# A change to a kernel

A Trainium2 kernel in raw Bass for eight cores. Each change is traced through the code before it is run; then its result is given, and at the end why.

## The inputs

From the reference program:

~~~python
kernel_name = 'mk_prb_d1_jaxref_1024_a08d0b'
def setup_inputs(seed: int = 0):
    np.random.seed(seed)
    _w = jnp.asarray
    def _L0_attn_setup():
        import jax, jax.numpy as jnp
        import numpy as np
        NUM_HEADS = 16
        PAD_ID = 0.0
        key = jax.random.key(seed)
        ks = jax.random.split(key, 9)
        B, T, C = (2, 2048, 1024)
        x = jax.random.normal(ks[0], (B, T, C), dtype=jnp.float32)
        lim = (6.0 / (C + C)) ** 0.5
        def w(k):
            return jax.random.uniform(k, (C, C), dtype=jnp.float32, minval=-lim, maxval=lim)
        def b(k):
            return jax.random.uniform(k, (C,), dtype=jnp.float32)
        return {'x': x, 'wq_w': w(ks[1]), 'wq_b': b(ks[2]), 'wk_w': w(ks[3]), 'wk_b': b(ks[4]), 'wv_w': w(ks[5]), 'wv_b': b(ks[6]), 'wo_w': w(ks[7]), 'wo_b': b(ks[8])}
    _L0_attn_in = _L0_attn_setup()
    def _L0_ffn_setup():
        import jax, jax.numpy as jnp
        import numpy as np
        B, S, D_MODEL, D_HIDDEN = (4, 2048, 1024, 4096)
        def act_quant(x):
            scale = 127.0 / jnp.clip(jnp.max(jnp.abs(x), axis=-1, keepdims=True), 1e-05)
            return jnp.clip(jnp.round(x * scale), -128, 127) / scale
        def weight_quant(w):
            scale = 1.0 / jnp.clip(jnp.mean(jnp.abs(w)), 1e-05)
            return jnp.clip(jnp.round(w * scale), -1, 1) / scale
        def bit_linear(x, w):
            xq = x + jax.lax.stop_gradient(act_quant(x) - x)
            wq = w + jax.lax.stop_gradient(weight_quant(w) - w)
            return jnp.einsum('bsd,hd->bsh', xq, wq)
        def depthwise_conv1d(x_bcl, w, b):
            y = jax.lax.conv_general_dilated(x_bcl, w, window_strides=(1,), padding=[(1, 1)], dimension_numbers=('NCH', 'OIH', 'NCH'), feature_group_count=x_bcl.shape[1])
            return y + b[None, :, None]
        key = jax.random.key(seed)
        ks = jax.random.split(key, 5)
        lim1 = 1.0 / np.sqrt(D_MODEL)
        lim2 = 1.0 / np.sqrt(D_HIDDEN)
        limc = 1.0 / np.sqrt(3.0)
        return {'x': jax.random.normal(ks[0], (B, S, D_MODEL), dtype=jnp.float32), 'w1': jax.random.uniform(ks[1], (D_HIDDEN, D_MODEL), jnp.float32, -lim1, lim1), 'conv_w': jax.random.uniform(ks[2], (D_HIDDEN, 1, 3), jnp.float32, -limc, limc), 'conv_b': jax.random.uniform(ks[3], (D_HIDDEN,), jnp.float32, -limc, limc), 'w2': jax.random.uniform(ks[4], (D_MODEL, D_HIDDEN), jnp.float32, -lim2, lim2)}
    _L0_ffn_in = _L0_ffn_setup()
    _d = {
        "L0_attn_x": _L0_attn_in["x"],
        "L0_attn_wq_w": _L0_attn_in["wq_w"],
        "L0_attn_wq_b": _L0_attn_in["wq_b"],
        "L0_attn_wk_w": _L0_attn_in["wk_w"],
        "L0_attn_wk_b": _L0_attn_in["wk_b"],
        "L0_attn_wv_w": _L0_attn_in["wv_w"],
        "L0_attn_wv_b": _L0_attn_in["wv_b"],
        "L0_attn_wo_w": _L0_attn_in["wo_w"],
        "L0_attn_wo_b": _L0_attn_in["wo_b"],
        "L0_ffn_w1": _L0_ffn_in["w1"],
        "L0_ffn_conv_w": _L0_ffn_in["conv_w"],
        "L0_ffn_conv_b": _L0_ffn_in["conv_b"],
        "L0_ffn_w2": _L0_ffn_in["w2"],
    }
    _x0 = _d["L0_attn_x"]
    _d["L0_attn_x"] = jax.random.normal(jax.random.fold_in(jax.random.key(seed), 1), (8, 2048, 1024), dtype=_x0.dtype)
    del _x0
    return _d
~~~

## The kernel

This version passes the check below. Parts that the changes do not touch are left out, as marked.

~~~python
import numpy as np
import ml_dtypes
from contextlib import ExitStack
import concourse.bass as bass
import concourse.mybir as mybir
from concourse.bass_utils import run_bass_kernel_spmd
from concourse.alu_op_type import AluOpType as OP
F32 = mybir.dt.float32
BF16 = mybir.dt.bfloat16
FP8 = mybir.dt.float8e4
I32 = mybir.dt.int32
RSEED = float(0x5F3759DF)
AF = mybir.ActivationFunctionType
AX = mybir.AxisListType.X
T, C, H, DH, DF = 2048, 1024, 16, 64, 4096
NT = T // 128
NCH = C // 128
NJC = DF // 128
NHP = H // 2
QB = 512
NQB = T // QB
TBS = 512
NTB = T // TBS
M32 = 12582912.0
M64 = 6755399441055744.0
EPS = 1e-5
# ... lines 27 to 29 left out
NP = 5
NB1 = 4
def _build():
    nc = bass.Bass("TRN2", target_bir_lowering=False)
    def din(name, shape, dt=F32):
        return nc.dram_tensor(name, list(shape), dt, kind="ExternalInput").ap()
# ... lines 36 to 45 left out
    out_d = nc.dram_tensor("out", [T, C], F32, kind="ExternalOutput").ap()
    w1q_d = nc.dram_tensor("w1q_stage", [NJC // 2, 128, 2048], FP8, kind="Internal").ap()
    w2q_d = nc.dram_tensor("w2q_stage", [NJC // 2, 128, 2048], FP8, kind="Internal").ap()
    res_d = nc.dram_tensor("res_stage", [T, C], F32, kind="Internal").ap()
    st = ExitStack()
    E = st.enter_context
    semn, cnt = {}, {}
    def sem(name):
        if name not in semn:
            semn[name] = E(nc.semaphore(name))
            cnt[name] = 0
        return semn[name]
    def inc(name, by=1):
        sem(name); cnt[name] += by
        return cnt[name]
    def val(name):
        sem(name); return cnt[name]
    identf = E(nc.sbuf_tensor("identf_s", [128, 128], F32))
    identb = E(nc.sbuf_tensor("identb_s", [128, 128], BF16))
    ones128 = E(nc.sbuf_tensor("ones128_s", [128, 128], F32))
    bqc = E(nc.sbuf_tensor("bqc", [128, 8], F32))
    bkc = E(nc.sbuf_tensor("bkc", [128, 8], F32))
    bvc = E(nc.sbuf_tensor("bvc", [128, 8], F32))
    cws = E(nc.sbuf_tensor("cws", [128, 96], F32))
    cwe = E(nc.sbuf_tensor("cwe_s", [128, 192], F32))
    cbc = E(nc.sbuf_tensor("cbc", [128, 32], F32))
    meff = E(nc.sbuf_tensor("meff", [128, 1], F32))
    meffneg = E(nc.sbuf_tensor("meffneg", [128, 1], F32))
    keep = E(nc.sbuf_tensor("keep", [128, 16], F32))
    negm = E(nc.sbuf_tensor("negm", [128, 16], F32))
    rstd = E(nc.sbuf_tensor("rstd", [128, 16], F32))
    nmr = E(nc.sbuf_tensor("nmr", [128, 16], F32))
    mvar = E(nc.sbuf_tensor("mvar", [128, 2 * 16], F32))
    mvv = mvar.ap().rearrange("p (t k) -> p t k", k=2)
    ln_w = E(nc.sbuf_tensor("ln_w", [128, 4 * 2], F32))
    shc = E(nc.sbuf_tensor("shc", [128, 16], F32))
    bst = E(nc.sbuf_tensor("bst", [128, 2 * 12], F32))
    wsum = E(nc.sbuf_tensor("wsum", [128, 2 * 32], F32))
    sw = E(nc.sbuf_tensor("sw", [128, 2], F32))
    mw = E(nc.sbuf_tensor("mw", [128, 2], F32))
    tiny = E(nc.sbuf_tensor("tiny", [128, 16], F32))
    mx4 = E(nc.sbuf_tensor("mx4", [128, 4], F32))
    rc4 = E(nc.sbuf_tensor("rc4", [128, 4], F32))
    rden = E(nc.sbuf_tensor("rden", [128, 8], F32))
    xqT = E(nc.sbuf_tensor("xqT", [128, NCH * 2048], BF16))
    xqTv = xqT.ap().rearrange("p (c t) -> p c t", c=NCH)
    att = ExitStack()
    A = att.enter_context
    xnT = A(nc.sbuf_tensor("xnT", [128, NCH * 2048], BF16))
    xnTv = xnT.ap().rearrange("p (c t) -> p c t", c=NCH)
    wv_sb = A(nc.sbuf_tensor("wv_sb", [128, 2 * 4096], BF16))
    wqk = A(nc.sbuf_tensor("wqk", [128, 4 * 1024], BF16))
    g_xh = nc.sbuf_tensor("xhead", [128, 8 * 1024], F32); xh = g_xh.__enter__()
    g_xh.__exit__(None, None, None)
    ctx = A(nc.sbuf_tensor("ctx", [128, NCH * 2048], BF16))
    ctxv = ctx.ap().rearrange("p (c t) -> p c t", c=NCH)
    strm = A(nc.sbuf_tensor("strm", [128, 4 * 1024], F32))
    g_z8 = nc.sbuf_tensor("z8", [128, 4 * 1024], FP8); z8 = g_z8.__enter__()
    g_z8.__exit__(None, None, None)
    qbuf = A(nc.sbuf_tensor("qbuf", [128, 2 * 1024], BF16))
    kT = A(nc.sbuf_tensor("kroll", [128, 2 * 2048], BF16))
    kTv = kT.ap().rearrange("p (s t) -> p s t", s=2)
    qz = A(nc.sbuf_tensor("qz", [128, 4 * 1024], BF16))
    v_sb = A(nc.sbuf_tensor("v_sb", [128, NT * H * 65], BF16))
    v_v = v_sb.ap().rearrange("p (t h d) -> p t h d", t=NT, h=H)
    probs = A(nc.sbuf_tensor("probs", [128, NP * 1024], BF16))
    cn = A(nc.sbuf_tensor("cn", [128, 2 * 512], BF16))
    cnv = cn.ap().rearrange("p (s q d) -> p s q d", s=2, q=4)
    psV = A(nc.psum_tensor("psV", [128, 1024], F32))
    psQ = A(nc.psum_tensor("psQ", [128, 1024], F32))
    psS = A(nc.psum_tensor("psS", [128, 2048], F32))
    blk = E(nc.Block())
    def on(engname, fn):
        getattr(blk, engname)(fn)
    def w_src(ch):
        if ch < W1CH:
            r, h = ch // 4, ch % 4
            return w1_d[r * 128:(r + 1) * 128, h * 1024:(h + 1) * 1024]
        return w2_d[(ch - W1CH) * 128:(ch - W1CH + 1) * 128, :]
    NW = W1CH + W2CH
    NIT = NHP * NQB
    NSTEP = NIT * NT
    HS = NT - 5
# ... lines 129 to 153 left out
    for kind, n in strm_items:
        for part in range(parts[kind]):
# ... lines 156 to 158 left out
            if kind == "x" and part == 3:
                ready_x[n] = i
            if kind == "m" and part == 0:
                ready_m = i
        acc += weight[kind]
# ... lines 164 to 170 left out
    for it in range(NIT):
# ... lines 172 to 176 left out
        if it < NIT - 2:
            big.insert(1 if it >= 4 else 0, ("q", it + 2, 0))
        for m, job in enumerate(big):
            due[job] = max(HS + 1, s0 + (0, 4, 8, 10)[m])
# ... lines 181 to 187 left out
    kinds = ["v", "v"]
    cur, nxt = None, 0
    credit = 0.0
    for step in range(HS, NSTEP):
        cap = cap_full if step < 25 * NT else cap_less
        credit = min(credit + cap[step % NT], 4.0)
        while credit > 0.3:
            if cur is None:
                ready = [jb for jb in wait_list if due[jb] <= step]
                if not ready or step < ends[-2] + evac_steps[kinds[-2]]:
                    break
                small = [jb for jb in ready if jb[0] in "txm"]
                cur, nxt = (small or ready)[0], 0
                wait_list.remove(cur)
            step_pieces[step].append((cur, nxt))
            credit -= piece_cost[cur[0]]
            nxt += 1
            if nxt == n_pieces[cur[0]]:
                ends.append(step)
                kinds.append(cur[0])
                cur = None
    assert cur is None and not wait_list, (cur, wait_list)
    first_z = min(i for i in range(NSTEP) for e in step_strm[i] if e[0] == "z")
    done_at = {jb: step for step in range(NSTEP) for jb, p in step_pieces[step]}
    assert done_at[("m", 0, 0)] < first_z and done_at[("x", NT - 1, 1)] < first_z
    assert all(done_at[("q", it, 0)] < it * NT - 2 for it in range(2, NIT))
    assert all(done_at[("k", hp, b)] < hp * 64 + 4 * b - 2 for hp in range(1, NHP) for b in range(4))
    assert all(done_at[("v", ti, q)] < q * 128 + ti - 1 for q in range(1, 4) for ti in range(NT))
    last_piece = {k: n - 1 for k, n in n_pieces.items()}
    step_jobs = {i: [j for j, p in step_pieces[i] if p == last_piece[j[0]]] for i in range(NSTEP)}
# ... lines 218 to 221 left out
    NJOB = len(jobs)
    J_QKV = max(n for n, j in enumerate(jobs) if j[0] in "kqv") + 1
    J_X = max(n for n, j in enumerate(jobs) if j[0] == "x") + 1
# ... lines 225 to 228 left out
    def slot(j):
        n = jidx[j] % 2
        return psQ[:, n * 512:(n + 1) * 512]
    loads = [e for e in strm_items if e[0] in "wxz"]
    lidx = {e: n for n, e in enumerate(loads)}
    def strm_slot(e):
        b = lidx[e] % 4
        return strm[:, b * 1024:(b + 1) * 1024]
    def a_sync(q):
# ... lines 238 to 243 left out
        def z_store(ch):
# ... lines 245 to 247 left out
            if ch < W1CH:
# ... lines 249 to 251 left out
                src = src.rearrange("p (j m) -> p j m", j=4)
            else:
                m = ch - W1CH
                dst = w2q_d[m // 2, :, (m % 2) * 1024:(m % 2 + 1) * 1024]
            q.dma_start(out=dst, in_=src).then_inc(sem(f"wqst{b}"), 16)
        for n, (kind, m) in enumerate(loads):
            b = n % 4
            if n >= 4:
                q.wait_ge(sem("sm_done"), n - 3)
            src = x_d[m * 128:(m + 1) * 128, :] if kind == "x" else w_src(m)
            q.dma_start(out=strm[:, b * 1024:(b + 1) * 1024],
                        in_=src).then_inc(sem(f"sm_l{b}"), 16)
            if n >= 4 and loads[n - 4][0] == "z":
                z_store(loads[n - 4][1])
        for ch in range(NW - 4, NW):
            z_store(ch)
    on("sync", a_sync)
    WQST = 16 * (NW // 4)
    def a_gload(g):
# ... lines 271 to 274 left out
        def dep(instr):
            instr.then_inc(sem("gv"), 1)
            gv[0] += 1
            g.wait_ge(sem("gv"), gv[0])
        def rsqrt(p):
            cols = slice(2 * p, 2 * p + 2)
            ve, y, a, b = (ln_w[:, 2 * k:2 * k + 2] for k in range(4))
            g.wait_ge(sem("ln_v"), 2 * (p + 1))
            dep(g.tensor_scalar(ve, mvv[:, cols, 1], EPS, None, OP.add))
            dep(g.tensor_scalar(y.bitcast(I32), ve.bitcast(I32), -0.5, RSEED, OP.mult, OP.add))
            for r in range(3):
# ... lines 286 to 290 left out
            dep(g.tensor_tensor(rstd[:, cols], y, a, OP.mult))
            dep(g.tensor_scalar(negm[:, cols], mvv[:, cols, 0], -1.0, None, OP.mult))
            g.tensor_tensor(nmr[:, cols], negm[:, cols], rstd[:, cols],
                            OP.mult).then_inc(sem("ln_s"), 1)
# ... lines 295 to 319 left out
    def a_scalar_consts(s):
        s.dma_start(out=identb[:], in_=idb_d[:]).then_inc(sem("cstb"), 16)
        for dst, src in [(bqc[:], bq_d[:]), (bkc[:], bk_d[:])]:
            s.dma_start(out=dst, in_=src).then_inc(sem("cstq"), 16)
    on("scalar", a_scalar_consts)
    CST = 16 * 6
    def a_scalar(s):
        def norm(i):
            if i % 2 == 0:
                s.wait_ge(sem("ln_s"), i // 2 + 1)
            if i >= 2:
                s.wait_ge(sem("ln_t"), 2 * (i - 1))
            b = i % 2
            s.activation(out=qbuf[:, b * 1024:(b + 1) * 1024],
                         in_=xh[:, (i % 8) * 1024:(i % 8 + 1) * 1024],
                         func=AF.Identity, bias=nmr[:, i:i + 1],
                         scale=rstd[:, i:i + 1]).then_inc(sem("ln_x"), 1)
        def tile_evac(i):
            for half in range(2):
                n = 2 * i + half
                s.wait_ge(sem("ln_t"), n + 1)
                s.activation(out=xnTv[:, 4 * half:4 * half + 4, i * 128:(i + 1) * 128],
                             in_=psS[:, 1024 + half * 512:1536 + half * 512].rearrange(
                                 "p (c t) -> p c t", c=4),
                             func=AF.Identity).then_inc(sem("ln_e"), 1)
        def exps(i):
            s.wait_ge(sem("p_s"), i + 1)
            if i >= NP:
                s.wait_ge(sem("p_pv"), i - NP + 1)
            b = 0 if i < HS else i % 2
            s.activation(out=probs[:, (i % NP) * 1024:(i % NP + 1) * 1024],
                         in_=psS[:, b * 1024:(b + 1) * 1024],
                         func=AF.Exp, scale=0.125, bias=-B0).then_inc(sem("p_e"), 1)
# ... lines 353 to 362 left out
    def a_tensor(t):
# ... lines 364 to 377 left out
        def piece(job, p):
            kind, a, b = job
            if p == 0 and jidx[job] >= 2:
                t.wait_ge(sem("pq_ev"), jidx[job] - 1)
            ps = slot(job)
# ... lines 383 to 412 left out
            elif kind == "x":
                t.wait_ge(sem("xq_w"), a + 1)
                for j in range(4):
                    o = (a % 2) * 1024 + (4 * b + j) * 128
                    mm = t.matmul(ps[:, j * 128:(j + 1) * 128], qbuf[:, o:o + 128], identb[:],
                                  start=True, stop=True)
            else:
                t.wait_ge(sem("ws_r"), 1)
                mm = t.matmul(ps[:, 0:2], ones128[:], tiny[:, 2:4], start=True, stop=True)
            if p == last_piece[kind]:
                mm.then_inc(sem("pq_pe"), 1)
        def scores(g):
# ... lines 425 to 430 left out
            elif g > HS:
                t.wait_ge(sem("p_e"), g - 1)
            b = 0 if g < HS else g % 2
            if kc == 0:
                t.wait_ge(sem("pq_ev"), jidx[("q", it, 0)] + 1)
            if it % NQB == 0 and kc % 4 == 0:
                t.wait_ge(sem("pq_ev"), jidx[("k", hp, kc // 4)] + 1)
            for hh in range(2):
# ... lines 439 to 443 left out
        def pv(g):
# ... lines 445 to 449 left out
            for hh in range(2):
                if kc == 0 and it >= 1:
                    t.wait_ge(sem("cn_w"), 2 * (it - 1) + hh + 1)
                for qt in range(4):
                    o = (g % NP) * 1024 + hh * 512 + qt * 128
                    mm = t.matmul(psV[:, hh * 512 + qt * 65:hh * 512 + (qt + 1) * 65],
                                  probs[:, o:o + 128], v_v[:, kc, 2 * hp + hh, :],
                                  start=(kc == 0 and qt == 0), stop=(kc == NT - 1),
                                  skip_group_check=True)
            mm.then_inc(sem("p_pv"), 1)
# ... lines 460 to 479 left out
    def a_vector(v):
# ... lines 481 to 484 left out
        v.wait_ge(sem("p0v"), 2)
        v.tensor_scalar(tiny[:, 1:2], tiny[:, 0:1], 2.0 ** 30, None,
                        OP.mult).then_inc(sem("p0v"), 1)
        v.wait_ge(sem("p0v"), 3)
        v.tensor_scalar(meff[:], tiny[:, 1:2], M64, M32,
                        OP.mult, OP.add).then_inc(sem("p0v"), 1)
        v.wait_ge(sem("p0v"), 4)
        v.tensor_scalar(meffneg[:], meff[:], -1.0, None, OP.mult).then_inc(sem("p0v"), 1)
        v.wait_ge(sem("p0v"), 5)
        dv = [0]
        def dep(instr):
            instr.then_inc(sem("dv"), 1)
            dv[0] += 1
        def stats(i):
            b = i % 8
            c = lambda j, k: bst[:, (i % 2) * 12 + j:(i % 2) * 12 + k]
            xt = xh[:, b * 1024:(b + 1) * 1024]
            v.wait_ge(sem(f"x_l{b}"), 16 * (i // 8 + 1))
            v.bn_stats(c(0, 6), xt[:, 0:512])
            dep(v.bn_stats(c(6, 12), xt[:, 512:1024]))
            v.wait_ge(sem("dv"), dv[0])
            dep(v.bn_aggr(mvar[:, 2 * i:2 * i + 2], c(0, 12)))
            v.wait_ge(sem("dv"), dv[0])
            v.tensor_scalar(keep[:, i:i + 1], xt[:, 0:1], mvar[:, 2 * i:2 * i + 1], 0.0,
                            OP.subtract, OP.not_equal).then_inc(sem("ln_v"), 1)
        def evac(job):
            kind, a, b = job
            ps = slot(job)
            v.wait_ge(sem("pq_pe"), jidx[job] + 1)
            if kind == "k":
                if a >= 2:
                    v.wait_ge(sem("p_s"), 64 * (a - 1))
                v.tensor_scalar(kTv[:, a % 2, b * 512:(b + 1) * 512], ps, bkc[:, a:a + 1], None,
                                OP.add).then_inc(sem("pq_ev"), 1)
            elif kind == "q":
                hp, o = a // NQB, (a % 4) * 1024
                if a == 0:
                    v.wait_ge(sem("qz0"), 1)
                if a >= 4:
                    v.wait_ge(sem("p_s"), NT * (a - 3))
                v.tensor_scalar(qz[0:64, o:o + 512], ps[0:64, :], bqc[0:64, hp:hp + 1], None,
                                OP.add)
                v.tensor_scalar(qz[64:128, o + 512:o + 1024], ps[64:128, :],
                                bqc[64:128, hp:hp + 1], None, OP.add).then_inc(sem("pq_ev"), 1)
            elif kind == "v":
                v.tensor_scalar(v_v[:, a, 4 * b:4 * b + 4, 0:64],
                                ps[:, 0:256].rearrange("p (h d) -> p h d", h=4),
                                keep[:, a:a + 1], None, OP.mult)
                v.tensor_copy(v_v[:, a, 4 * b:4 * b + 4, 64:65],
                              keep[:, a:a + 1].unsqueeze(1).to_broadcast([128, 4, 1])
                              ).then_inc(sem("pq_ev"), 1)
            elif kind == "t":
                hp, qb = a // NQB, a % NQB
                v.tensor_scalar(ctxv[:, hp, qb * 512:(qb + 1) * 512], ps, bvc[:, hp:hp + 1], None,
                                OP.add).then_inc(sem("pq_ev"), 1)
            elif kind == "x":
                v.tensor_copy(xqTv[:, 4 * b:4 * b + 4, a * 128:(a + 1) * 128],
                              ps.rearrange("p (c t) -> p c t", c=4)).then_inc(sem("pq_ev"), 1)
            else:
                v.tensor_scalar(mw[:], ps[:, 0:2], 1.0 / (C * DF), 1e-5,
                                OP.mult, OP.max).then_inc(sem("pq_ev"), 1)
                v.wait_ge(sem("pq_ev"), jidx[job] + 1)
                v.reciprocal(sw[:], mw[:])
                v.tensor_scalar(cws[:], cws[:], mw[:, 0:1], None, OP.mult)
                v.tensor_scalar(cwe[:], cwe[:], mw[:, 0:1], None,
                                OP.mult).then_inc(sem("wmv"), 1)
        def norm(it):
# ... lines 552 to 565 left out
        def strm_wait(e):
            n = lidx[e]
            v.wait_ge(sem(f"sm_l{n % 4}"), 16 * (n // 4 + 1))
        def strm_task(kind, n, part):
# ... lines 570 to 573 left out
            elif kind == "x":
# ... lines 575 to 582 left out
                elif part == 2:
                    v.wait_ge(sem("dv"), dv[0])
                    dep(v.tensor_scalar(tiny[:, 6:7], tiny[:, 5:6], 1e-5, None, OP.max))
                    v.wait_ge(sem("dv"), dv[0])
                    v.tensor_scalar(tiny[:, 7:8], tiny[:, 6:7], 1.0 / 127.0, None, OP.mult)
                    dep(v.reciprocal(tiny[:, 8:9], tiny[:, 6:7]))
                    v.wait_ge(sem("dv"), dv[0])
                    dep(v.tensor_scalar(tiny[:, 9:10], tiny[:, 8:9], 127.0, None, OP.mult))
                else:
                    v.wait_ge(sem("dv"), dv[0])
                    v.tensor_scalar(xt, xt, tiny[:, 9:10], meff[:, 0:1],
                                    OP.mult, OP.add).then_inc(sem("xq_a"), 1)
                    v.wait_ge(sem("xq_a"), 2 * n + 2)
                    if n < 2:
                        v.wait_ge(sem("ln_t"), 2 * NT)
                    else:
                        v.wait_ge(sem("pq_pe"), jidx[("x", n - 2, 1)] + 1)
                    xqv = v.tensor_scalar(qbuf[:, (n % 2) * 1024:(n % 2 + 1) * 1024], xt,
# ... lines 601 to 603 left out
            elif kind == "m":
                v.wait_ge(sem("sm_done"), lidx[("w", NW - 1)] + 1)
                v.reduce_sum(tiny[:, 2:3], wsum[:, 0:W1CH], axis=AX)
                v.reduce_sum(tiny[:, 3:4], wsum[:, W1CH:NW], axis=AX).then_inc(sem("ws_r"), 1)
            else:
                wt = strm_slot((kind, n))
                if part == 0:
                    strm_wait((kind, n))
                    v.wait_ge(sem("wmv"), 1)
                    sc = sw[:, 0:1] if n < W1CH else sw[:, 1:2]
                    v.tensor_scalar(wt, wt, sc, 1.0, OP.mult, OP.min).then_inc(sem("wz"), 1)
                elif part == 1:
                    v.wait_ge(sem("wz"), 2 * n + 1)
                    v.tensor_scalar(wt, wt, -1.0, meff[:, 0:1],
                                    OP.max, OP.add).then_inc(sem("wz"), 1)
                else:
                    v.wait_ge(sem("wz"), 2 * n + 2)
                    if n < 4:
                        v.wait_ge(sem("pq_pe"), J_X)
                    else:
                        v.wait_ge(sem(f"wqst{n % 4}"), 16 * (n // 4))
                    v.tensor_scalar(z8[:, (n % 4) * 1024:(n % 4 + 1) * 1024], wt,
                                    meffneg[:, 0:1], None, OP.add, saturate=False).then_inc(
                                        sem("wqv"), 1)
                    v.engine_nop().then_inc(sem("sm_done"), 1)
        for i in range(NT + 4):
            if i < NT:
                stats(i)
            if i == 4:
                v.wait_ge(sem("cstq"), 16 * 2)
            if 3 <= i:
                for job in head_after[i - 3]:
                    evac(job)
        v.wait_ge(sem("cst"), CST)
        for i in range(HS, NSTEP):
            it, s = divmod(i, NT)
            if s == 1 and it >= 1:
                norm(it - 1)
            for kind, n, part in step_strm[i]:
                strm_task(kind, n, part)
            for job in step_jobs[i]:
                evac(job)
        norm(NIT - 1)
        evac(("t", NIT - 1, 0))
    on("vector", a_vector)
    att.close()
    psA = E(nc.psum_tensor("psA", [128, 2048], F32))
    psC = E(nc.psum_tensor("psC", [128, 1536], F32))
    psX = E(nc.psum_tensor("psX", [128, 512], F32))
    NHR = 52
    NHQ = 4
    NB2 = 6
    LAG = 6
    NPAIR = (NTB - 1) * NJC
    NM2 = NPAIR + NJC
    g_wo = nc.sbuf_tensor("wo_bf", [128, 8 * 1024], BF16); wo_bf = g_wo.__enter__()
    g_wo.__exit__(None, None, None)
    hq = E(nc.sbuf_tensor("hq", [128, NHQ * 512], BF16))
    w2q_sb = E(nc.sbuf_tensor("w2q_sb", [128, NB2 * 2048], FP8))
    xarea = E(nc.sbuf_tensor("xarea", [128, 4 * 1024], F32))
    xb = xarea[:, 0:3 * 1024]
    bob = xarea[:, 3 * 1024:4 * 1024]
    xo = xarea
    w1q_sb = E(nc.sbuf_tensor("w1q_sb", [128, NB1 * 2048], FP8))
    ab = E(nc.sbuf_tensor("ab", [128, 4 * 512], F32))
    u_sb = E(nc.sbuf_tensor("u_sb", [128, 3 * 512], F32))
    shb_sb = E(nc.sbuf_tensor("shb_sb", [128, 512], F32))
    h_act = E(nc.sbuf_tensor("h_act", [128, NHR * 512], F32))
    amw = E(nc.sbuf_tensor("amw", [128, 2 * 512], F32))
    dg = amw[:, 512:1024]
    edge = E(nc.sbuf_tensor("edge", [128, NJC * 6], F32))
    def mbank(g):
        return psC[:, (g % 3) * 512:(g % 3) * 512 + 512]
    def gbank(k, j):
        if k == 2 * NTB - 1:
            return psX[:, 0:512] if j == 3 else psC[:, j * 512:(j + 1) * 512]
        return psA[:, j * 512:(j + 1) * 512]
    def h_slot(g):
        return (g + 16) % NHR
    def h_unit(r):
        if r >= NPAIR:
            o = h_slot(r) * 512
            return h_act[:, o:o + 512]
        tb, half, p = r // 32, (r % 32) // 16, r % 16
        o = h_slot(tb * NJC + 2 * p) * 512
        return h_act[:, o:o + 1024].rearrange("p (j t) -> p j t", j=2)[
            :, :, half * 256:(half + 1) * 256]
    def shb_unit(r):
        if r >= NPAIR:
            return shb_sb[:]
        half = (r % 32) // 16
        return shb_sb[:, half * 256:(half + 1) * 256].unsqueeze(1).to_broadcast([128, 2, 256])
    def hq_unit(r):
        o = (r % NHQ) * 512
        if r >= NPAIR:
            return hq[:, o:o + 512]
        return hq[:, o:o + 512].rearrange("p (j t) -> p j t", j=2)
    def w2_load_of(r):
        return r if r < NPAIR else NPAIR + (r - NPAIR) // 2
    def w2_step_after(n):
        return n + 1 if n < NPAIR else NPAIR + 2 * (n - NPAIR) + 2
    NW2 = NPAIR + NJC // 2
    def p5_gload(g):
        g.wait_ge(sem("pq_pe"), J_QKV)
        for cc in range(NCH):
            g.dma_start(out=wo_bf[:, cc * 1024:(cc + 1) * 1024],
                        in_=wo_d[cc * 128:(cc + 1) * 128, :]).then_inc(sem("pj_wo"), 16)
            inc("pj_wo", 16)
    on("gpsimd", p5_gload)
    PJWO = val("pj_wo")
    def p5_gpsimd(g):
        g.wait_ge(sem("pj_bob"), 16)
        for ti in range(NT):
# ... lines 717 to 721 left out
        for r in range(NM2):
            g.wait_ge(sem("f_chs"), min(r // NJC, NTB - 1) + 1)
            if r >= 2:
                g.wait_ge(sem("f_q"), r - 1)
            g.tensor_tensor(h_unit(r), h_unit(r), shb_unit(r), OP.mult).then_inc(sem("f_qa"), 1)
    on("gpsimd", p5_gpsimd)
    def p5_scalar(s):
# ... lines 729 to 731 left out
        def center_tap(tb, jc):
# ... lines 733 to 737 left out
            if g >= 3:
                s.wait_ge(sem("f_si"), g - 2)
            lo, hi = (1 if tb >= 1 else 0), (511 if 1 <= tb < NTB - 1 else 512)
            if tb >= 1:
                e = jc * 6 + 2 * tb - 2
# ... lines 743 to 750 left out
        def silu_one(tb, jc):
            g = tb * NJC + jc
            s.wait_ge(sem("f_cv"), g + 1)
            if g >= NHR:
                tp, jp = divmod(g - NHR, NJC)
                s.wait_ge(sem("f_q"), 32 * tp + 16 + jp // 2 + 1)
            o = h_slot(g) * 512
            s.activation(out=h_act[:, o:o + 512], in_=u_sb[:, (g % 3) * 512:(g % 3 + 1) * 512],
                         func=AF.Silu, bias=cbc[:, jc:jc + 1]).then_inc(sem("f_si"), 1)
        def abs_one(tb, jc):
            g = tb * NJC + jc
            s.wait_ge(sem("f_si"), g + 1)
            if g >= 4:
                s.wait_ge(sem("f_am"), g // 2 - 1)
            o = h_slot(g) * 512
            s.activation(out=ab[:, (g % 4) * 512:(g % 4 + 1) * 512], in_=h_act[:, o:o + 512],
                         func=AF.Abs).then_inc(sem("f_ab"), 1)
        def scale_rows(tb):
            s.wait_ge(sem("f_chb"), tb + 1)
            if tb >= 1:
                s.wait_ge(sem("f_qa"), tb * NJC)
            s.activation(out=shb_sb[:], in_=psX[:, 0:512],
                         func=AF.Identity).then_inc(sem("f_chs"), 1)
        NG = NTB * NJC
        for g in range(NG + 3):
            tb, jc = divmod(g, NJC)
            if 1 <= tb < NTB and jc == 5:
                scale_rows(tb - 1)
            if g < NG:
# ... lines 780 to 786 left out
    def p5_tensor(t):
        def proj(ti):
            for co in range(2):
                n = ti * 2 + co
                if n >= 4:
                    t.wait_ge(sem("pj_ev"), n - 3)
                for cc in range(NCH):
                    mm = t.matmul(psA[:, (n % 4) * 512:(n % 4) * 512 + 512],
                                  ctxv[:, cc, ti * 128:(ti + 1) * 128],
                                  wo_bf[:, cc * 1024 + co * 512:cc * 1024 + (co + 1) * 512],
                                  start=(cc == 0), stop=(cc == NCH - 1))
                mm.then_inc(sem("pj_o"), 1)
        def mm1(tb, jc):
            g = tb * NJC + jc
            n, b = g // 2, (g // 2) % NB1
            t.wait_ge(sem(f"f_w1l{b}"), 16 * (n // NB1 + 1))
            o = b * 2048 + (g % 2) * 128
            if g >= 3:
                t.wait_ge(sem("f_cv"), g - 2)
            for cc in range(NCH):
                mm = t.matmul(mbank(g),
                              w1q_sb[:, o + cc * 256:o + cc * 256 + 128],
                              xqTv[:, cc, tb * 512:tb * 512 + 512],
                              start=(cc == 0), stop=(cc == NCH - 1))
            if tb == 0:
                if jc >= 1:
                    t.wait_ge(sem("f_e"), jc)
                for cc in range(NCH):
                    halo = xqT[:, cc * 2048 + 511:cc * 2048 + 511 + 1536].rearrange(
                        "p (b w) -> p b w", b=3)[:, :, 0:2]
                    mm = t.matmul(psX[:, jc * 6:jc * 6 + 6],
                                  w1q_sb[:, o + cc * 256:o + cc * 256 + 128],
                                  halo, start=(cc == 0), stop=(cc == NCH - 1))
            mm.then_inc(sem("f_m1"), 1)
        def mm2_one(k, r, j, jc, col):
            o = (r % NHQ) * 512 + col
            w = (w2_load_of(r) % NB2) * 2048 + (jc % 2) * 1024 + (j % 2) * 512
            return t.matmul(gbank(k, j), hq[:, o:o + 128], w2q_sb[:, w:w + 512],
                            start=(jc == 0), stop=(jc == NJC - 1))
        def w2_wait(r):
            n = w2_load_of(r)
            t.wait_ge(sem(f"f_w2l{n % NB2}"), 16 * (n // NB2 + 1))
        def mm2_pair(r):
            k, p = r // 16, r % 16
            t.wait_ge(sem("f_q"), r + 1)
            w2_wait(r)
            if p in (0, 15):
                for j in range(4):
                    if p == 0 and k >= 1:
                        t.wait_ge(sem("f_fin"), 4 * (k - 1) + j + 1)
                    for m in range(2):
                        mm = mm2_one(k, r, j, 2 * p + m, m * 256 + (j // 2) * 128)
                    if p == 15 and j < 3:
                        mm.then_inc(sem("f_bk"), 1)
            else:
                for m in range(2):
                    for j in range(4):
                        mm = mm2_one(k, r, j, 2 * p + m, m * 256 + (j // 2) * 128)
            mm.then_inc(sem("f_m2"), 1)
        def chain_max(tb):
            t.wait_ge(sem("f_cha"), tb + 1)
            if tb >= 1:
                t.wait_ge(sem("f_chs"), tb)
            for j in range(4):
                mm = t.transpose(psX[:, j * 128:(j + 1) * 128],
                                 amw[:, j * 128:(j + 1) * 128], identf[:])
            mm.then_inc(sem("f_cht"), 1)
        def chain_rows(tb):
            t.wait_ge(sem("f_chd"), 4 * (tb + 1))
            for j in range(4):
                mm = t.matmul(psX[:, j * 128:(j + 1) * 128], ones128[:],
                              dg[:, j * 128:(j + 1) * 128], start=True, stop=True)
            mm.then_inc(sem("f_chb"), 1)
        t.wait_ge(sem("p_e"), NSTEP)
        mm1(0, 0)
        j_t = ("t", NIT - 1, 0)
        t.wait_ge(sem("pq_ev"), jidx[j_t] - 1)
        t.wait_ge(sem("cn_w"), 2 * NIT)
        for j in range(4):
            mm = t.matmul(slot(j_t)[:, j * 128:(j + 1) * 128], cnv[:, (NIT - 1) % 2, j, :],
                          identb[:], start=True, stop=True)
        mm.then_inc(sem("pq_pe"), 1)
        mm1(0, 1)
        t.wait_ge(sem("pq_ev"), NJOB)
        t.wait_ge(sem("pj_wo"), PJWO)
        for ti in range(NT):
            proj(ti)
            for jc in (2 * ti + 2, 2 * ti + 3):
                if jc < NJC:
                    mm1(0, jc)
        for tb in range(1, NTB):
            for jc in range(NJC):
                mm1(tb, jc)
                r = (tb - 1) * NJC + jc - LAG
                if r == 0:
                    t.wait_ge(sem("pj_ev"), 2 * NT)
                if r >= 0:
                    mm2_pair(r)
                if jc == 3:
                    chain_max(tb - 1)
                if jc == 4:
                    chain_rows(tb - 1)
        for r in range(NPAIR - LAG, NPAIR):
            mm2_pair(r)
            if r == NPAIR - 3:
                chain_max(NTB - 1)
            if r == NPAIR - 1:
                chain_rows(NTB - 1)
        t.wait_ge(sem("f_chs"), NTB)
        t.wait_ge(sem("f_cv"), NTB * NJC)
        k6, k7 = 2 * NTB - 2, 2 * NTB - 1
        for jc in range(NJC - 4):
            r = NPAIR + jc
            t.wait_ge(sem("f_q"), r + 1)
            w2_wait(r)
            for j in range(4):
                if jc == 0:
                    t.wait_ge(sem("f_fin"), 4 * (k6 - 1) + j + 1)
                mm2_one(k6, r, j, jc, (j // 2) * 128)
            for j in range(4):
                mm = mm2_one(k7, r, j, jc, 256 + (j // 2) * 128)
            mm.then_inc(sem("f_m2"), 1)
        for jc in range(NJC - 4, NJC):
            t.wait_ge(sem("f_q"), NPAIR + jc + 1)
            w2_wait(NPAIR + jc)
        for k, col in ((k6, 0), (k7, 256)):
            for j in range(4):
                for jc in range(NJC - 4, NJC):
                    mm = mm2_one(k, NPAIR + jc, j, jc, col + (j // 2) * 128)
                mm.then_inc(sem("f_bk"), 1)
    on("tensor", p5_tensor)
    def p5_vector(v):
        v.wait_ge(sem("wmv"), 1)
        def evac(ti):
            b = ti % 3
            for co in range(2):
                n = ti * 2 + co
                v.wait_ge(sem("pj_o"), n + 1)
                v.wait_ge(sem("pj_xb"), ti + 1)
                dst = xb[:, b * 1024 + co * 512:b * 1024 + (co + 1) * 512]
                v.tensor_tensor(dst, psA[:, (n % 4) * 512:(n % 4) * 512 + 512], dst,
                                OP.add).then_inc(sem("pj_ev"), 1)
        def conv(tb, jc):
            g = tb * NJC + jc
            ub = g % 3
            ps = mbank(g)
            ua = u_sb[:, ub * 512:(ub + 1) * 512]
            if tb == 0:
                v.wait_ge(sem("f_m1"), g + 1)
                v.tensor_tensor(edge[:, jc * 6:jc * 6 + 6], psX[:, jc * 6:jc * 6 + 6],
                                cwe[:, jc * 6:jc * 6 + 6], OP.mult).then_inc(sem("f_e"), 1)
            v.wait_ge(sem("f_c1"), g + 1)
            v.scalar_tensor_tensor(ua[:, 1:512], ps[:, 0:511], cws[:, jc * 3:jc * 3 + 1],
                                   ua[:, 1:512], OP.mult, OP.add).then_inc(sem("f_o2"), 1)
            v.wait_ge(sem("f_o2"), g + 1)
            tap3 = v.scalar_tensor_tensor(ua[:, 0:511], ps[:, 1:512],
                                          cws[:, jc * 3 + 2:jc * 3 + 3],
                                          ua[:, 0:511], OP.mult, OP.add)
            if tb >= 1:
                tap3.then_inc(sem("f_cv"), 1)
            else:
                tap3.then_inc(sem("f_o3"), 1)
                v.wait_ge(sem("f_o3"), g + 1)
                v.wait_ge(sem("f_e"), jc + 1)
                v.tensor_tensor(ua[:, 511:512], ua[:, 511:512],
                                edge[:, jc * 6 + 1:jc * 6 + 2], OP.add).then_inc(sem("f_cv"), 1)
        def amax(tb, p):
            n = tb * 16 + p
            v.wait_ge(sem("f_ab"), 2 * n + 2)
            pair = ab[:, (n % 2) * 1024:(n % 2 + 1) * 1024]
            if p == 0:
                if tb >= 1:
                    v.wait_ge(sem("f_chb"), tb)
                v.tensor_copy(amw[:], pair).then_inc(sem("f_am"), 1)
            else:
                v.wait_ge(sem("f_am"), n)
                v.tensor_tensor(amw[:], amw[:], pair, OP.max).then_inc(sem("f_am"), 1)
        def amax_fold(tb):
            v.wait_ge(sem("f_am"), 16 * tb + 16)
            v.tensor_tensor(amw[:, 0:512], amw[:, 0:512], amw[:, 512:1024],
                            OP.max).then_inc(sem("f_cha"), 1)
        def chain(tb):
            v.wait_ge(sem("f_cht"), tb + 1)
            v.reduce_max(mx4[:], psX[:, 0:512].rearrange("p (j t) -> p j t", j=4),
                         axis=AX).then_inc(sem("f_v"), 1)
            v.wait_ge(sem("f_v"), 4 * tb + 1)
            v.tensor_scalar(mx4[:], mx4[:], 1e-5, None, OP.max).then_inc(sem("f_v"), 1)
            v.wait_ge(sem("f_v"), 4 * tb + 2)
            v.reciprocal(rc4[:], mx4[:]).then_inc(sem("f_v"), 1)
            v.tensor_scalar(shc[:, tb * 4:tb * 4 + 4], mx4[:], 1.0 / 127.0, mw[:, 1:2],
                            OP.mult, OP.mult).then_inc(sem("f_v"), 1)
            v.wait_ge(sem("f_v"), 4 * tb + 4)
            for j in range(4):
                v.tensor_scalar(dg[:, j * 128:(j + 1) * 128], identf[:], rc4[:, j:j + 1],
                                127.0, OP.mult, OP.mult).then_inc(sem("f_chd"), 1)
        def rnd(r):
            v.wait_ge(sem("f_qa"), r + 1)
            if r >= NHQ:
                v.wait_ge(sem("f_m2"), r - NHQ + 1)
            v.tensor_scalar(hq_unit(r), h_unit(r), meff[:, 0:1], meffneg[:, 0:1],
                            OP.add, OP.add).then_inc(sem("f_q"), 1)
        def finals(k):
            tb, half = k // 2, k % 2
            for j in range(4):
                if k >= 2 * NTB - 2:
                    v.wait_ge(sem("f_bk"), 3 * (2 * NTB - 2) + 4 * (k % 2) + j + 1)
                elif j < 3:
                    v.wait_ge(sem("f_bk"), 3 * k + j + 1)
                else:
                    v.wait_ge(sem("f_m2"), 16 * (k + 1))
                b = (k % 2) * 2 + j // 2
                if j % 2 == 0:
                    v.wait_ge(sem(f"f_xl{b}"), 16 * (k // 2 + 1))
                ti = tb * 4 + half * 2 + j // 2
                osl = xo[:, b * 1024 + (j % 2) * 512:b * 1024 + (j % 2) * 512 + 512]
                v.scalar_tensor_tensor(osl, gbank(k, j), shc[:, ti:ti + 1], osl,
                                       OP.mult, OP.add).then_inc(sem("f_fin"), 1)
        for ti in range(NT):
            for jc in (2 * ti, 2 * ti + 1):
                conv(0, jc)
                if jc >= 5 and jc % 2 == 1:
                    amax(0, (jc - 5) // 2)
            evac(ti)
        for tb in range(1, NTB):
            for jc in range(NJC):
                if jc == 21:
                    finals(2 * tb - 2)
                if jc == 5 and tb >= 2:
                    finals(2 * tb - 3)
                r = (tb - 1) * NJC + jc - LAG + 1
                if r >= 0:
                    rnd(r)
                conv(tb, jc)
                if jc == 0:
                    amax(tb - 1, 14)
                if jc == 2:
                    amax(tb - 1, 15)
                    amax_fold(tb - 1)
                if jc == 3:
                    chain(tb - 1)
                if jc >= 5 and jc % 2 == 1:
                    amax(tb, (jc - 5) // 2)
        for r in range(NPAIR - LAG + 1, NPAIR):
            rnd(r)
            if r == NPAIR - LAG + 1:
                amax(NTB - 1, 14)
            if r == NPAIR - LAG + 2:
                amax(NTB - 1, 15)
                amax_fold(NTB - 1)
            if r == NPAIR - 3:
                chain(NTB - 1)
        finals(2 * NTB - 3)
        for jc in range(NJC):
            rnd(NPAIR + jc)
        finals(2 * NTB - 2)
        finals(2 * NTB - 1)
    on("vector", p5_vector)
    def p5_sync(q):
        def x_load(ti):
            b = ti % 3
            if ti >= 3:
                q.wait_ge(sem(f"pj_st{b}"), 16 * (ti // 3))
            q.dma_start(out=xb[:, b * 1024:(b + 1) * 1024],
                        in_=x_d[ti * 128:(ti + 1) * 128, :]).then_inc(sem(f"pj_xl{b}"), 16)
        def res_store(ti):
            b = ti % 3
            q.wait_ge(sem("pj_ev"), 2 * ti + 2)
            q.dma_start(out=res_d[ti * 128:(ti + 1) * 128, :],
                        in_=xb[:, b * 1024:(b + 1) * 1024]).then_inc(sem(f"pj_st{b}"), 16)
            inc(f"pj_st{b}", 16)
        def w1_load(n):
            b = n % NB1
            if n >= NB1:
                q.wait_ge(sem("f_m1"), 2 * (n - NB1) + 2)
            q.dma_start(out=w1q_sb[:, b * 2048:(b + 1) * 2048],
                        in_=w1q_d[n % (NJC // 2)]).then_inc(sem(f"f_w1l{b}"), 16)
        def w2_load(n):
            if n >= NB2:
                q.wait_ge(sem("f_m2"), w2_step_after(n - NB2))
            q.dma_start(out=w2q_sb[:, (n % NB2) * 2048:(n % NB2 + 1) * 2048],
                        in_=w2q_d[n % 16]).then_inc(sem(f"f_w2l{n % NB2}"), 16)
        def xr_load(k):
            for m in range(2):
                b = (k % 2) * 2 + m
                if k >= 2:
                    q.wait_ge(sem(f"f_st{b}"), 16 * (k // 2))
                ti = 2 * k + m
                q.dma_start(out=xo[:, b * 1024:(b + 1) * 1024],
                            in_=res_d[ti * 128:(ti + 1) * 128, :]).then_inc(sem(f"f_xl{b}"), 16)
        def out_store(k):
            for m in range(2):
                b = (k % 2) * 2 + m
                ti = 2 * k + m
                q.wait_ge(sem("f_fin"), 4 * k + 2 * m + 2)
                q.dma_start(out=out_d[ti * 128:(ti + 1) * 128, :],
                            in_=xo[:, b * 1024:(b + 1) * 1024]).then_inc(sem(f"f_st{b}"), 16)
                inc(f"f_st{b}", 16)
        q.wait_ge(sem("pq_pe"), J_QKV)
        q.dma_start(out=bob, in_=bob_d[:]).then_inc(sem("pj_bob"), 16)
        for ti in range(3):
            x_load(ti)
        q.wait_ge(sem("wqv"), NW)
        for b in range(4):
            q.wait_ge(sem(f"wqst{b}"), WQST)
        for n in range(NB1):
            w1_load(n)
        for ti in range(NT):
            res_store(ti)
            w1_load(ti + NB1)
            if ti >= 1 and ti + 2 < NT:
                x_load(ti + 2)
        q.wait_ge(sem("pj_o"), 2 * NT)
        NW1 = NTB * NJC // 2
        for i in range(NJC, NTB * NJC):
            n = i // 2 + NB1
            if i % 2 == 1 and n < NW1:
                w1_load(n)
            if NJC <= i < NJC + NB2:
                w2_load(i - NJC)
            if i == NJC + 4:
                for b in range(3):
                    q.wait_ge(sem(f"pj_st{b}"), val(f"pj_st{b}"))
                xr_load(0)
                xr_load(1)
            r = i - NJC - LAG
            if r >= 0:
                w2_load(r + NB2)
                k = r // 16
                if k >= 1 and r % 16 == 3:
                    out_store(k - 1)
                if k >= 1 and r % 16 == 10 and k + 1 < 2 * NTB - 2:
                    xr_load(k + 1)
        for n in range(NPAIR - LAG + NB2, NW2):
            w2_load(n)
            if n == NPAIR + NB2 + 1:
                out_store(2 * NTB - 3)
                xr_load(2 * NTB - 2)
            if n == NPAIR + NB2 + 6:
                xr_load(2 * NTB - 1)
        out_store(2 * NTB - 2)
        out_store(2 * NTB - 1)
        for b in range(4):
            q.wait_ge(sem(f"f_st{b}"), val(f"f_st{b}"))
    on("sync", p5_sync)
    st.close()
    return nc
_NC_CACHE = [None]
def kernel(L0_attn_x, L0_attn_wq_w, L0_attn_wq_b, L0_attn_wk_w, L0_attn_wk_b,
           L0_attn_wv_w, L0_attn_wv_b, L0_attn_wo_w, L0_attn_wo_b,
           L0_ffn_w1, L0_ffn_conv_w, L0_ffn_conv_b, L0_ffn_w2):
    f32 = lambda a: np.ascontiguousarray(np.asarray(a, dtype=np.float32))
    x = f32(L0_attn_x)
    def colswizzle(w, nb, bw):
        wt = np.asarray(w, dtype=np.float32).T
        return np.ascontiguousarray(
            wt.reshape(8, 128, nb, bw).transpose(2, 1, 0, 3).reshape(nb, 128, 8 * bw))
    wq_t = colswizzle(L0_attn_wq_w, 8, 128)
    wk_t = colswizzle(L0_attn_wk_w, 8, 128)
    wv_t = colswizzle(L0_attn_wv_w, 4, 256)
    wo_t = f32(np.asarray(L0_attn_wo_w).T)
# ... lines 1147 to 1154 left out
    cwe = f32(np.tile(cw.reshape(128, 32, 3)[:, :, (0, 2)], (1, 1, 3)).reshape(128, 192))
    ones128 = np.ones((128, 128), dtype=np.float32)
    identf = np.eye(128, dtype=np.float32)
    identb = np.eye(128, dtype=ml_dtypes.bfloat16)
    if _NC_CACHE[0] is None:
        _NC_CACHE[0] = _build()
    nc = _NC_CACHE[0]
# ... lines 1162 to 1170 left out
~~~

## The check

Each version is built for the chip and then run in the instruction-level simulator with its race detector on. The run must end, and the outputs must be finite and agree with the reference within bounds. A version can fail by a data race, a semaphore race, a deadlock, NaN or inf, wrong values, a read of memory that it has not written, or a refusal by the build. The simulator fills memory that was never written with NaN and refuses most reads of bytes that still belong to an earlier tile. The race detector takes semaphore waits and drains, with what follows from them, as order. Queue order serves between TensorE's matmuls and transposes, except in the row-tile case below; on another engine it does not order a compute instruction's write after an earlier compute instruction's read, whatever the distance. It also counts as data races, when nothing orders them, two engines on one PSUM bank and 32-partition quadrant, reads included; two matmuls from different row tiles of one tiling mode into one bank and quadrant; and two Pool instructions in which different Q7 cores both read or both write the same 16 partitions, the cores being counted from each operand's start partition. A wait on an engine's compute instruction covers its earlier compute instructions. Most reads of SBUF or PSUM bytes last written under another tensor's name are refused, padding included.

## Change 1, to the kernel above

~~~diff
--- before.py
+++ after.py
@@ -654,8 +654,20 @@
     NHQ = 4
     NB2 = 6
     LAG = 6
+    LAG_END = 10
     NPAIR = (NTB - 1) * NJC
     NM2 = NPAIR + NJC
+    R_END = NPAIR - LAG_END
+    step_at, nr = {}, 0
+    for g in range(NJC + LAG, NTB * NJC):
+        if g // NJC < NTB - 1 or g % NJC not in (8, 14, 20, 26):
+            step_at[g] = nr
+            nr += 1
+    assert nr == R_END
+    step_at[NTB * NJC] = R_END
+    NPT = 12
+    m1_after = [range(2 + (5 * ti + 1) // 2, 2 + (5 * ti + 6) // 2) for ti in range(NPT)]
+    assert m1_after[NPT - 1].stop == NJC
     g_wo = nc.sbuf_tensor("wo_bf", [128, 8 * 1024], BF16); wo_bf = g_wo.__enter__()
     g_wo.__exit__(None, None, None)
     hq = E(nc.sbuf_tensor("hq", [128, NHQ * 512], BF16))
@@ -869,39 +881,51 @@
         mm1(0, 1)
         t.wait_ge(sem("pq_ev"), NJOB)
         t.wait_ge(sem("pj_wo"), PJWO)
-        for ti in range(NT):
+        for ti in range(NPT):
             proj(ti)
-            for jc in (2 * ti + 2, 2 * ti + 3):
-                if jc < NJC:
-                    mm1(0, jc)
+            for jc in m1_after[ti]:
+                mm1(0, jc)
         for tb in range(1, NTB):
             for jc in range(NJC):
+                if tb == 1 and NPT + jc < NT:
+                    proj(NPT + jc)
                 mm1(tb, jc)
-                r = (tb - 1) * NJC + jc - LAG
+                r = step_at.get(tb * NJC + jc)
                 if r == 0:
                     t.wait_ge(sem("pj_ev"), 2 * NT)
-                if r >= 0:
+                if r is not None:
                     mm2_pair(r)
                 if jc == 3:
                     chain_max(tb - 1)
                 if jc == 4:
                     chain_rows(tb - 1)
-        for r in range(NPAIR - LAG, NPAIR):
+        for r in range(R_END, NPAIR):
             mm2_pair(r)
-            if r == NPAIR - 3:
+            if r == R_END + 4:
                 chain_max(NTB - 1)
-            if r == NPAIR - 1:
+            if r == R_END + 6:
                 chain_rows(NTB - 1)
         t.wait_ge(sem("f_chs"), NTB)
         t.wait_ge(sem("f_cv"), NTB * NJC)
         k6, k7 = 2 * NTB - 2, 2 * NTB - 1
-        for jc in range(NJC - 4):
+        for jc in range(2):
             r = NPAIR + jc
             t.wait_ge(sem("f_q"), r + 1)
             w2_wait(r)
             for j in range(4):
+                mm2_one(k7, r, j, jc, 256 + (j // 2) * 128)
+        for jc in range(2):
+            r = NPAIR + jc
+            for j in range(4):
                 if jc == 0:
                     t.wait_ge(sem("f_fin"), 4 * (k6 - 1) + j + 1)
+                mm = mm2_one(k6, r, j, jc, (j // 2) * 128)
+            mm.then_inc(sem("f_m2"), 1)
+        for jc in range(2, NJC - 4):
+            r = NPAIR + jc
+            t.wait_ge(sem("f_q"), r + 1)
+            w2_wait(r)
+            for j in range(4):
                 mm2_one(k6, r, j, jc, (j // 2) * 128)
             for j in range(4):
                 mm = mm2_one(k7, r, j, jc, 256 + (j // 2) * 128)
@@ -1001,21 +1025,23 @@
                 osl = xo[:, b * 1024 + (j % 2) * 512:b * 1024 + (j % 2) * 512 + 512]
                 v.scalar_tensor_tensor(osl, gbank(k, j), shc[:, ti:ti + 1], osl,
                                        OP.mult, OP.add).then_inc(sem("f_fin"), 1)
-        for ti in range(NT):
-            for jc in (2 * ti, 2 * ti + 1):
+        for ti in range(NPT + 1):
+            for jc in (m1_after[ti - 1] if ti >= 1 else range(2)):
                 conv(0, jc)
                 if jc >= 5 and jc % 2 == 1:
                     amax(0, (jc - 5) // 2)
-            evac(ti)
+            if ti < NPT:
+                evac(ti)
         for tb in range(1, NTB):
             for jc in range(NJC):
-                if jc == 21:
-                    finals(2 * tb - 2)
-                if jc == 5 and tb >= 2:
-                    finals(2 * tb - 3)
-                r = (tb - 1) * NJC + jc - LAG + 1
-                if r >= 0:
+                r = step_at.get(tb * NJC + jc)
+                if r is not None and r % 16 == 15:
+                    finals(r // 16)
+                r = step_at.get(tb * NJC + jc + 1)
+                if r is not None:
                     rnd(r)
+                if tb == 1 and NPT + jc < NT:
+                    evac(NPT + jc)
                 conv(tb, jc)
                 if jc == 0:
                     amax(tb - 1, 14)
@@ -1026,17 +1052,19 @@
                     chain(tb - 1)
                 if jc >= 5 and jc % 2 == 1:
                     amax(tb, (jc - 5) // 2)
-        for r in range(NPAIR - LAG + 1, NPAIR):
+        for r in range(R_END + 1, NPAIR):
             rnd(r)
-            if r == NPAIR - LAG + 1:
+            if r == R_END + 1:
                 amax(NTB - 1, 14)
-            if r == NPAIR - LAG + 2:
+            if r == R_END + 4:
                 amax(NTB - 1, 15)
                 amax_fold(NTB - 1)
-            if r == NPAIR - 3:
+            if r == R_END + 6:
                 chain(NTB - 1)
+        rnd(NPAIR)
+        rnd(NPAIR + 1)
         finals(2 * NTB - 3)
-        for jc in range(NJC):
+        for jc in range(2, NJC):
             rnd(NPAIR + jc)
         finals(2 * NTB - 2)
         finals(2 * NTB - 1)
@@ -1090,9 +1118,13 @@
             q.wait_ge(sem(f"wqst{b}"), WQST)
         for n in range(NB1):
             w1_load(n)
+        n = NB1
         for ti in range(NT):
             res_store(ti)
-            w1_load(ti + NB1)
+            units = m1_after[ti].start if ti < NPT else NJC
+            while 2 * (n - NB1) + 2 <= units:
+                w1_load(n)
+                n += 1
             if ti >= 1 and ti + 2 < NT:
                 x_load(ti + 2)
         q.wait_ge(sem("pj_o"), 2 * NT)
@@ -1108,15 +1140,15 @@
                     q.wait_ge(sem(f"pj_st{b}"), val(f"pj_st{b}"))
                 xr_load(0)
                 xr_load(1)
-            r = i - NJC - LAG
-            if r >= 0:
+            r = step_at.get(i)
+            if r is not None:
                 w2_load(r + NB2)
                 k = r // 16
                 if k >= 1 and r % 16 == 3:
                     out_store(k - 1)
                 if k >= 1 and r % 16 == 10 and k + 1 < 2 * NTB - 2:
                     xr_load(k + 1)
-        for n in range(NPAIR - LAG + NB2, NW2):
+        for n in range(R_END + NB2, NW2):
             w2_load(n)
             if n == NPAIR + NB2 + 1:
                 out_store(2 * NTB - 3)
~~~

### Trace

1. The diff, hunk by hunk.
- Constants: `LAG_END = 10`, `R_END`, table `step_at` (pair step r run at unit g), `NPT = 12`, lists `m1_after`.
- `p5_tensor`: 12 projections spread among `mm1(0, jc)`, and the other 4 put in tb=1. The pair steps follow `step_at`, the tail starts at `R_END`, and the first two k7/k6 steps are reordered. Touches psA, psC, psX, f_q, f_m2, f_fin, f_bk.
- `p5_vector`: matching conv/evac order; `finals` and `rnd` follow `step_at`; the tail moves. Touches f_q, f_fin, pj_ev, amw, hq.
- `p5_sync`: w1 loads are paced by `m1_after`; w2, xr and out steps by `step_at`; the w2 tail starts at `R_END + NB2`.

2. The table. NTB=4, NJC=32, NPAIR=96, R_END=86. The loop runs g=38..127, 90 values, and drops g=104, 110, 116, 122, so nr=86 and the assert holds.
- tb=1: g=38..63 gives r=0..25. tb=2: g=64..95 gives r=26..57.
- tb=3: g=96..103 gives 58..65; 105..109 gives 66..70; 111..115 gives 71..75; 117..121 gives 76..80; 123..127 gives 81..85. `step_at[128]`=86.

3. `m1_after`: ti=0 gives 2,3,4; ti=1 gives 5,6; ti=2 gives 7,8,9; ti=11 gives 30,31. One stop is the next start, (5ti+6)//2 on both sides, and the last stop is 32, so the second assert holds.

4. Can the new projection order block? Tensor: proj(0), mm1 2,3,4, proj(1), mm1 5,6. Vector: conv 0,1, evac(0), conv 2,3,4, evac(1). `t.wait_ge(sem("f_e"), jc)` in mm1(0,5) needs the edge of conv(0,4), which the vector reaches after evac(0); that evac needs proj(0) and `pj_xb`. `pj_ev >= n - 3` in proj(ti) needs evac(ti-2), queued before the convs of `m1_after[ti-2]`. For ti=12..15 both sides place proj/evac before unit 32..35, and `pj_ev >= 2*NT` at r=0 (g=38) still guards psA before the first mm2. It closes.

5. Sync w1 loads: `while 2 * (n - NB1) + 2 <= units`. Units 2,5,7,10,12 load n=4; 5; 6; 7,8; 9. ti=11 (30 units) loads 17,18; ti=12 (32) loads 19 and stops at n=20. The later loop begins with i=33, n=16+4=20, so nothing is skipped or loaded twice. mm1(g) needs load g//2, whose threshold 2(g//2)-6 is at most g-6, below the start of the preceding window. That load therefore waits on an earlier evac, not on its own consumer.

6. Sync w2: `w2_load(r + NB2)` covers n=6..91 and the tail begins at 92. Each waits f_m2 for a pair step that tensor runs at the same unit. Contiguous.

7. `finals`: r%16==15 falls at r=15 (g=53), 31 (69), 47 (85), 63 (101), 79 (g=120). finals(5) stays explicit after the loop. In iteration 120 finals(4) needs pair 79, which tensor runs after mm1(120); that needs conv(117) and rnd(79), and rnd(79) is queued in iteration 119. No cycle there by itself.

8. Does later rounding in tb=3 starve another user of f_q? `silu_one` reuses h_act slots, NHR=52: `s.wait_ge(sem("f_q"), 32 * tp + 16 + jp // 2 + 1)`. At g=52 the old unit is 0, so f_q >= 17, that is rnd(16), queued in vector iteration 53 before conv(53), since `step_at[54]`=16. At g=115: old unit 63, tp=1, jp=31, f_q >= 64, rnd(63), queued in iteration 100. Both are early enough.

9. At g=116: g-NHR=64, tp=2, jp=0, so silu(116) waits f_q >= 81. Only `rnd` increments f_q in the printed lines, once per r in order, so the 81st increment is rnd(80). From step 2, r=80 belongs to g=121, and `r = step_at.get(tb * NJC + jc + 1)` queues rnd(80) in vector iteration 120, after conv(119) of iteration 119. Before the change, r = 64 + jc - 5 = 80 gave jc=21, iteration 117. The dropped units 104, 110 and 116 account for the three-unit delay.

10. What does conv(119) need? `v.wait_ge(sem("f_c1"), g + 1)` is f_c1 >= 120, the center tap of unit 119. The center_tap body is partly left out, but it shows `if g >= 3: s.wait_ge(sem("f_si"), g - 2)`: f_si >= 117 for unit 119. u_sb has three slots, so unit 119 (119%3=2) reuses unit 116's. f_si is incremented once per `silu_one`, in order, so the 117th is silu(116).

11. The loop closes: silu(116) waits rnd(80); rnd(80) sits behind conv(119) on the vector queue; conv(119) waits center_tap(119); center_tap(119) waits silu(116). The Trainium skill's PSUM page describes the ScalarE and VectorE queues as strict FIFO, and each waiting engine stands at its wait. rnd(80) cannot pass conv(119).

12. Could another increment release it? The increment on f_c1 lies in left-out lines, but conv's threshold g+1 fixes one count per unit, made by the tap. The placement of scalar calls in lines 780 to 786 is not shown, but the cycle does not depend on it: center_tap(119) waits for f_si 117 wherever it is issued. gpsimd only waits on f_q. With no other f_q producer, one more iteration of delay than the u_sb ring allows is fatal; rnd(80) in iteration 119, before conv(119), would have been the latest workable place.

13. Does the vector reach iteration 119 at all? Of the `rnd` steps, silu(115) needs only rnd(63). amax in iteration 117 waits f_ab >= 114, abs up to unit 113; iteration 119's amax comes after conv(119). rnd(79) precedes conv(119) and needs pair 75 (g=115) and gpsimd's step 79; both are free to run. So the earlier units complete and the stall is at unit 119.

14. Tail, briefly. chain_max at r=90 and chain(3) after rnd(92) pair with amax_fold after rnd(90). rnd(96) needs the scale rows from chain_rows at r=92. k7 begins in psC/psX after f_chs 4 and f_cv 128. k6 waits f_fin of finals(5), which follows rnd(97), and rnd(97) needs f_m2 94. This orders correctly but is never reached.

15. Forecast. No unordered access emerged in the earlier hunks: the moved psA, w1 and finals accesses keep their semaphores. The cycle of step 11 is certain on every schedule, since it rests on semaphore counts and queue order. The run should stop with VectorE, ScalarE and, behind them, TensorE and sync waiting.

Verdict before the run: it deadlocks (chance of passing: 4 in 100).

### Result

The version deadlocked.

~~~text
DeadlockException: Deadlock detected!
simulate(): machine quiescent with 5 timeline(s) still parked — deadlock:
  Core 0: DVE waits for ACT, ACT waits for DVE.
  Core 0: DVE is stuck at I-18707 (EventSemaphore, just before kernel.py:963): f_c1 (Sem159) is 119 and must be >= 120. ACT I-14170 (Activation, kernel.py:761) would add 1, but comes 8 instructions after I-14162, where ACT is stuck; 8 more instructions would add to it.
  Core 0: ACT is stuck at I-14162 (EventSemaphore, just before kernel.py:770): f_q (Sem157) is 80 and must be >= 81. DVE I-18726 (TensorScalarPtr, kernel.py:1010) would add 1, but comes 19 instructions after I-18707, where DVE is stuck; 47 more instructions would add to it.
  Core 0: SP is stuck at I-19362 (EventSemaphore, just before kernel.py:1094): f_m2 (Sem176) is 80 and must be >= 81. PE I-16936 (Matmult, kernel.py:836) would add 1, but comes 13 instructions after I-16923, where PE is stuck; 43 more instructions would add to it.
  Core 0: PL is stuck at I-12867 (EventSemaphore, just before kernel.py:738): f_q (Sem157) is 80 and must be >= 81. DVE I-18726 (TensorScalarPtr, kernel.py:1010) would add 1, but comes 19 instructions after I-18707, where DVE is stuck; 47 more instructions would add to it.
  Core 0: PE is stuck at I-16923 (EventSemaphore, just before kernel.py:836): f_q (Sem157) is 80 and must be >= 81. DVE I-18726 (TensorScalarPtr, kernel.py:1010) would add 1, but comes 19 instructions after I-18707, where DVE is stuck; 47 more instructions would add to it.
~~~

## Trying a fix

Steps 9 to 12 found it: `f_c1` 119 holds `conv(119)`, `f_q` 80 holds `silu(116)`, and the missing rnd(80) is queued behind. rnd(81) slips too: iteration 122, latest 121 for `silu(118)`. The third drop must follow unit 120, leaving four drops.

~~~diff
--- before.py
+++ after.py
@@ -661,5 +661,5 @@
     step_at, nr = {}, 0
     for g in range(NJC + LAG, NTB * NJC):
-        if g // NJC < NTB - 1 or g % NJC not in (8, 14, 20, 26):
+        if g // NJC < NTB - 1 or g % NJC not in (8, 14, 26, 30):
             step_at[g] = nr
             nr += 1
~~~

Drops at units 104, 110, 122 and 126 still leave 86 steps. rnd(80) to rnd(85) fall in iterations 119, 120, 122, 123, 124 and 126, against limits 119, 121, 123, 125, 127 and 129. finals(4) now precedes rnd(80) in iteration 119, but pair 79 needs only mm1(119) and rnd(79), so no cycle returns. The remaining risk is the tail, which the first run never reached; its counts and order close on paper. Chance of passing: 88 in 100.

The patched version passed the check.

The run confirms that the cycle is gone and that the tail, unreached before, completes; it was not run on a chip. The patch cures the fault: `rnd(80)` and `rnd(81)` now precede the convs that need them. Four drops remain, but the last two come later, so the lag grows later. Queuing these two `rnd` calls earlier, with the drops left as they were, should also serve; that was not run. "pair 79 needs only mm1(119) and rnd(79)" omits `w2_wait(r)`, whose load is issued earlier.

## Why change 1 failed

The deciding rule is that the step which frees a reused `h_act` slot must stand on the vector queue before the conv that the blocked ScalarE has still to feed. It comes from the waits in `silu_one`, the center tap and `conv`.

The passing kernel kept it by rounding r = 80 in iteration 117. The Trainium skill's PSUM page calls both queues strict FIFO, so a chip would hang too (not run).

The trace in hindsight. The forecast was right. Steps 9 to 11 decided it and hold; the `f_si` 117 wait is read from the code, not printed in the message. Pool, which step 15 did not list among the waiting engines, waits on `f_q` too. Step 10 rested on the partly left-out tap body, and step 12 named the unshown scalar call order; the message settles the order, placing the needed ACT instruction 8 after the stuck one. Step 13's claim that earlier units finish is borne out by the two counts in the message. The tail of step 14 was not reached in the failing run; the patched version ran through it and passed.

To carry over. When a change delays one engine's steps relative to its loop, recompute for each slot-reuse wait which iteration now issues the releasing step, and check that it comes before the wait on that engine which the blocked engine must satisfy.
